# A change to a kernel

A Trainium2 kernel in raw Bass. Each change is traced through the code before it is run; then its result is given, and at the end why.

## The inputs

From the reference program:

~~~python
kernel_name = 'mk_gnn_resnorm_d2_gnn_r8_07e23e'
~~~

The reference program's inputs, by name, type and shape:

~~~text
x: float32 [6250, 128]
src: int32 [100000]
dst: int32 [100000]
edge_attr_16: float32 [100000, 16]
L0_gnn_Wl: float32 [3, 128, 128]
L0_gnn_bl: float32 [3, 128]
L0_gnn_Wr: float32 [3, 128, 128]
L1_gnn_Wf: float32 [128, 272]
L1_gnn_bf: float32 [128]
L1_gnn_Ws: float32 [128, 272]
L1_gnn_bs: float32 [128]
L1_gnn_bn_gamma: float32 [128]
L1_gnn_bn_beta: float32 [128]
L1_gnn_ln_gamma: float32 [128]
L1_gnn_ln_beta: float32 [128]
~~~

## The kernel

This version passes the check below. Parts that the changes do not touch are left out, as marked.

~~~python
import concourse.bass as bass
from concourse import mybir
from concourse.alu_op_type import AluOpType as ALU
from contextlib import ExitStack
P = 128
N = 6250
E = 100000
F = 128
ED = 16
NW = -(-N // P)
NP = NW * P
QT = 4
NT = -(-E // (P * QT)) * QT
EP = NT * P
# ... lines 15 to 17 left out
NS = -(-(NT + NW - 1) // UB) * UB
NG = NS // G
NC = -(-NS // P)
# ... lines 21 to 24 left out
FA = F + 1
NQ = NT // QT
RQ = 12
SU = RQ * QT
AHEAD = 10
OHS = 4
RC = 7
SPAN = 12
KT = 256
GT = 10
NGR = -(-KT // GT)
KP = NGR * GT
ROWS = 8 * 14
CH = NT // ROWS
NTG = NT - KT
QG = NTG // QT
QD = -(-NGR // QT)
QL = QG + QD
IT = 7
TURNS = NGR
DTURNS = 9
PT = 2
DP = NGR // PT
NI1, NI2 = TURNS * IT, DTURNS * IT
NI = NI1 + NI2
LEAD, LEAD2 = NI1 - (QG + NW - 1), NI2 - (DP + NW - 1)
NIC = 2
# ... lines 52 to 65 stand in the diff
WOVEN = PAIRS_OF_TURNS * 2 + 1
LOOK = 2
COUNTS_AT = [2] * 10 + [3, 3, 2, 2]
COUNTS_LAST = [2, 3, 3, 2, 4, 3, 3]
SPLITS_AT = [[0], [1, 2], [3, 4], [5], [6]]
FIRST_SLOTS = 6
EA_TURNS = 16
EA_C = EP * ED // P // EA_TURNS
EA_GROUPS = [(0, 0), (0, 1), (0, 2), (1, 0), (1, 1), (1, 2), (2, 0), (2, 1)]
PAD = 1 << 20
EPS = 1e-5
# ... lines 77 to 83 stand in the diff
    ACT = mybir.ActivationFunctionType
    X = mybir.AxisListType.X
    ctx = ExitStack()
    with ctx:
        def sb(name, shape, dt=f32):
# ... lines 89 to 93 left out
        def every_partition(row, n):
            return bass.AP(row.tensor, row.offset, [[0, P], [1, n]])
# ... lines 96 to 98 left out
        dst_sorted = dram("dst_sorted", (NT, P), i32)
# ... lines 100 to 109 left out
        dense_dram = dram("dense_dram", (NGR * P, FA))
        counts_dram = dram("counts_dram", (NGR * P, NW * P), bf16)
        shared = sb("shared", [P, NW * F + UB * 2 * F])
        x_sb = shared[:, 0:NW * F]
        acc = sb("acc", [P, NW * FA])
# ... lines 115 to 117 left out
        dlo = sb("dlo", [P, NC * P])
        regs = sb("regs", [1, 3 * NC * P], i32)
        q_regs = sb("q_regs", [1, 6 * NIC * P], i32)
        srcT_sb = sb("srcT_sb", [P, NT], i32)
# ... lines 122 to 125 left out
        iota = sb("iota", [P, P])
# ... lines 127 to 140 left out
        q_ring = shared[:, NW * F + UB * 2 * F - RC * QT * 2 * F:NW * F + UB * 2 * F]
        msg = shared[:, 0:SU * FA].rearrange("p (u f) -> p u f", f=FA)
        idx = sb("idx", [P, SU], i32)
        work = sb("work", [P, 9728])
        hr = work[:, 0:896].rearrange("p (u f) -> p u f", f=F)
        hT = work[:, 896:1792].rearrange("p (u f) -> p u f", f=F)
        def hr_of(it):
            return work[:, bass.ds(it % 2 * 6272, CW * F)].rearrange("p (u f) -> p u f", f=F)
        h_two = [work[:, k * 896:(k + 1) * 896].rearrange("p (u f) -> p u f", f=F) for k in range(2)]
        h_all = pq[:, 0:NW * F].rearrange("p (w f) -> p w f", f=F)
# ... lines 151 to 162 stand in the diff
        part_sum, part_sq = work[:, 6400:6400 + P], work[:, 6528:6528 + P]
        x1c = work[:, 5376:6272].rearrange("p (u f) -> p u f", f=F)
        oh = work[:, 0:2048].rearrange("p (g t f) -> p g t f", g=GB, t=G)
        ohT = work[:, 2048:3072].rearrange("p (g t f) -> p g t f", g=2, t=G)
        pre = work[:, 3072:5120].rearrange("p (g t f) -> p g t f", g=2, t=G)
        lg = work[:, 5120:7168].rearrange("p (g t f) -> p g t f", g=2, t=G)
        gates = work[:, 7168:8192].rearrange("p (t f) -> p t f", t=G)
        mm = work[:, 8192:9216].rearrange("p (g t f) -> p g t f", g=2, t=G)
        ea_sb = sb("ea_sb", [P, RC * QT * P], bf16)
        f_oh = sb("f_oh", [P, P])
        src_c = ea_sb[:, 0:2 * NTG].bitcast(i32)
        cell_cols = ea_sb[:, 2 * NTG:2 * NTG + 6 * KP].bitcast(f32).rearrange("p (v k) -> p v k", v=3)
# ... lines 175 to 181 stand in the diff
        yp_sh = shared[:, Y_AT:Y_AT + (NW - IN_PQ) * YB // 2].bitcast(bf16)
        def y_parts(w, n):
            a, w_ = (yp_pq, w) if w < IN_PQ else (yp_sh, w - IN_PQ)
            return a[:, w_ * YB:(w_ + n) * YB].rearrange("p (u f) -> p u f", f=YB)
        c_at = [0]
        def scratch(n, rows=ROWS, dt=f32):
            t_ = shared[0:rows, c_at[0]:c_at[0] + n]
            c_at[0] += n
            assert c_at[0] <= NW * F + UB * 2 * F
            return t_ if dt == f32 else t_.bitcast(dt)
        dn_i, sn_i = scratch(CH * P, dt=i32), scratch(CH * P, dt=i32)
        hi_i, lo_i = scratch(CH * P, dt=i32), scratch(CH * P, dt=i32)
        assert c_at[0] >= FIRST_SLOTS * QT * FA
        sn_f, dn_f = scratch(CH * P), scratch(CH * P)
        cell_n, lo_f = scratch(CH * P), scratch(CH * P)
        iota_n = scratch(NTG, P)
# ... lines 198 to 212 left out
        perms = [pq[0:ROWS, 2400 + k * (NTG + KP):2400 + (k + 1) * (NTG + KP)] for k in range(4)]
        perms += [work[0:ROWS, at_:at_ + NTG + KP] for at_ in (3584, 6328, 8320)]
        assert 2400 + 4 * (NTG + KP) <= NW * F
# ... lines 216 to 225 left out
        def two(t_, c, a, b):
            o = c % 2 * (2 * CW)
            return t_[:, o + (0 if a else CW):o + (2 * CW if b else CW)]
# ... lines 229 to 231 left out
        at = [0]
        def part(n, dt=f32):
            v = pq[:, at[0]:at[0] + n]
            at[0] += n
            return v if dt == f32 else v.bitcast(dt)
        d_nat = part(NT + 1, i32)
        d_f = part(NT + 1)
        junk = part(NT)
        edge_row = work[:, 4480:4480 + NT].bitcast(i32)
        d_win = work[:, 5376:5376 + NT // 2].bitcast(bf16)
# ... lines 242 to 245 left out
        assert at[0] <= r_off and NC * P == 896
# ... lines 247 to 249 left out
        NB = NW + 1
# ... lines 251 to 283 left out
        ps = ctx.enter_context(nc.psum_tensor("ps", [P, 8, 512], f32))
# ... lines 285 to 310 left out
        s_ea = [sem(f"s_ea{g}") for g in range(RC)]
        s_load = [sem(f"s_load{q}") for q in range(RC)]
        s_piece = [sem(f"s_piece{p_}") for p_ in range(2)] + s_ea[RC - 2:RC]
# ... lines 314 to 349 left out
        def _(sp):
# ... lines 351 to 353 left out
            for name in FROM_ONE:
                sp.sem_inc(s[name], 3 if name == "counts_put" else 1)
# ... lines 356 to 374 left out
            with sp.If(unsorted > 0):
                sp.wait_ge(s["srcT_in"], 16)
                sp.wait_ge(s["nat_in"], 32)
                for p_, (from_dst, from_src, from_ea) in enumerate((
                        (dst, src, ea), (low_dst.rearrange("e o -> (e o)"), low_src.rearrange("e o -> (e o)"), low_ea))):
                    if p_:
                        sp.wait_ge(s["f_scattered"], NT * 48)
                    with sp.Fori(0, NT) as t:
                        sp.wait_ge(s["f_free"], t + (p_ * NT + 1))
# ... lines 384 to 388 left out
                sp.wait_ge(s["f_scattered"], 2 * NT * 48)
# ... lines 390 to 434 left out
            def sage_quads(layer):
                def quad(it, q, done):
# ... lines 437 to 445 left out
                    sp.wait_ge(s_quad[q], it * 64 + (layer * (QG // RQ) + 1) * 64)
                    sp.sem_inc(s["landed"], 1)
                def turn(it):
                    n = RQ if not isinstance(it, int) or it == 0 else RQ - AHEAD
                    first = it * RQ + (4 * NIC * P + AHEAD - RQ)
# ... lines 451 to 498 left out
            def give_indices(q, at):
                sp.dma_start(idx[:, q * QT:(q + 1) * QT], srcT_sb[:, bass.ds(at, QT)]).then_inc(s_load[q], 16)
            def give_edges(q, at):
                sp.dma_start(ea_sb[:, q * QT * P:(q + 1) * QT * P], ea_parts[:, bass.ds(at, QT * P)]).then_inc(s_ea[q], 16)
            def conv_quad(m, q, first, last):
                if not (first and q < 2):
                    sp.wait_ge(s_ea[(q - 2) % RC], (m if q < 2 else m + 1) * 16 + ea_given((q - 2) % RC))
                    sp.sem_inc(s["ea_landed"], 1)
                    sp.wait_ge(s_quad[(q - 2) % RC], (m if q < 2 else m + 1) * (QT * 16) + SAGE_LANDED)
# ... lines 508 to 535 left out
            for q in (RC - 2, RC - 1):
                sp.wait_ge(s_ea[q], NQ // RC * 16 + ea_given(q))
                sp.sem_inc(s["ea_landed"], 1)
                sp.wait_ge(s_quad[q], NQ // RC * QT * 16 + SAGE_LANDED)
# ... lines 540 to 555 left out
            sp.dma_start(out[last + nfull * P:N, :], hr[0:rest, nfull, :]).then_inc(s["o_written"], 16)
            sp.wait_ge(s["o_written"], 16 * (NCH + 1))
        @block.gpsimd
        def _(pool):
# ... lines 560 to 575 left out
            gp.affine_select(out=mask[:, :], in_=mask[:, :], compare_op=ALU.is_gt, fill=0.0,
                             base=N - (NW - 1) * P, pattern=[[0, P]], channel_multiplier=-1).then_inc(s["const"], 1)
# ... lines 578 to 582 left out
            with pool.If(unsorted > 0):
                for p_, (to_dst, to_src, to_ea) in enumerate(((low_dst, low_src, low_ea), (fb_dst, fb_src, fb_ea))):
                    with pool.Fori(0, NT) as t:
                        pool.wait_ge(s["f_pos"], t + (p_ * NT + 1))
# ... lines 587 to 591 left out
                        pool.wait_ge(s["f_scattered"], t * 48 + (p_ * NT + 1) * 48)
# ... lines 593 to 599 left out
            def sage_gathers(layer):
                def gathers(it, q):
                    pool.wait_ge(s_idx[q], it * 16 + index_given(q, layer * (QG // RQ) + 1))
# ... lines 603 to 609 left out
                if layer == 0:
                    first = FIRST_SLOTS * QT
                    pool.wait_ge(s["chosen"], 9)
                    gp.memset(msg[:, 0:first, F:FA], 1.0).then_inc(s["ones_col"], 1)
# ... lines 614 to 617 left out
                    gp.memset(msg[:, first:SU, F:FA], 1.0).then_inc(s["ones_col"], 1)
# ... lines 619 to 634 left out
            with pool.Fori(0, NQ // RC) as m:
                for q in range(RC):
                    pool.wait_ge(s_load[q], m * 16 + (GIVEN + (32 if q < FIRST_LOADS else 16)))
                    pool.wait_ge(s["slot_free"], m * RC + q + 1)
# ... lines 639 to 644 left out
        def _(pe):
# ... lines 646 to 680 left out
            with pe.If(unsorted > 0):
                for p_, bins in enumerate((P, NB)):
                    pe.wait_ge(s["cnt"], 2 + p_)
                    te.matmul(ps[:, 6, 0:bins], lhsT=ones[:, :], rhs=f_less[:, 0:bins], start=True, stop=True).then_inc(s["S"], 1)
                    with pe.Fori(0, NT) as t:
                        pe.wait_ge(s["f_onehot"], t + (p_ * NT + 1))
# ... lines 687 to 690 left out
            te.matmul(iota_ps, lhsT=ident[:, :], rhs=iota[:, :], start=True, stop=True).then_inc(s["tables_put"], 1)
# ... lines 692 to 695 left out
            half = NTG // 2
# ... lines 697 to 702 left out
            for c in range(CH):
                te.matmul(ps[:, 6, 0:KP], lhsT=column(cell_n, c), rhs=perms[c][:, NTG:NTG + KP], start=c == 0, stop=c == CH - 1)
                last = te.matmul(ps[:, 7, 100:100 + KP], lhsT=column(lo_f, c), rhs=perms[c][:, NTG:NTG + KP], start=c == 0, stop=c == CH - 1)
# ... lines 706 to 745 left out
            def sage_sums(layer):
# ... lines 747 to 751 left out
                def load_turn(it):
                    pe.reg_load(t_regs, q_regs[0:1, bass.ds(it * IT, IT)])
                    pe.reg_load(g_regs, q_regs[0:1, bass.ds(it * IT + NIC * P, IT)])
                    for i in range(IT):
                        pe.reg_alu(q_needed[i], t_regs[i], 1, ALU.max)
                        if layer:
                            pe.reg_alu(q_needed[i], q_needed[i], layer * QG, ALU.add)
                    return [pe.snap(r, min_val=0, max_val=(RQ - 1) * QT * FA) for r in g_regs]
# ... lines 760 to 771 stand in the diff
                    pe.wait_ge(s["landed"], q_needed[i])
                    for u in range(QT):
                        last = te.matmul(ps[:, SUM_BANKS[i], 0:FA], lhsT=oh4[:, OH_SLOTS[i], u, :],
                                         rhs=shared[:, bass.ds(place + u * FA, FA)], start=u == 0, stop=u == QT - 1)
                    last.then_inc(s["summed"], 1)
                def multiply(it):
                    pe.wait_ge(s["counts_put"], it * (GT * 2) + (layer * KP + GT) * 2 + 3)
                    pe.wait_ge(s["reduced"], it + (layer * NGR + 1))
                    pe.wait_ge(s["y_split"], NCH)
                    for w in range(NW):
                        last = te.matmul(ps[:, DENSE_BANK, 0:YB - 1], lhsT=counts[:, w, :], rhs=y_parts(w, 1)[:, 0, 0:YB - 1],
                                         start=w == 0, stop=w == NW - 1)
                    last.then_inc(s["multiplied"], 1)
                def multiply_piece(it, p_):
                    pe.wait_ge(s_piece[p_], it * 16 + ((layer - 1) * NGR + layer * tails(p_) + 1) * 16)
                    if p_ == 0:
                        pe.wait_ge(s["reduced"], it + (layer * NGR + 1))
                    pe.wait_ge(s["y_split"], layer * NCH + -(-PIECES[p_][1] // CW))
                    for w in range(*PIECES[p_]):
                        last = te.matmul(ps[:, DENSE_BANK, 0:YB - 1], lhsT=counts[:, w, :], rhs=y_parts(w, 1)[:, 0, 0:YB - 1],
                                         start=w == 0, stop=w == NW - 1)
                    last.then_inc(s["counted"], 1)
                def load_pairs(turn):
                    pe.reg_load(d_regs, q_regs[0:1, bass.ds(turn * IT + (NIC * P + NI1), IT)])
                    return [pe.snap(r, min_val=0, max_val=(NGR - PT) * FA) for r in d_regs]
                def pair_item(turn, i, place):
                    pe.wait_ge(s["counts_put"], turn * IT + (pairs_added(layer) + i + 1 - sum_back(i)))
                    pe.wait_ge(s["cells"], turn * IT + (KP + layer * (NI2 + LOOK) + i + 1))
                    for u in range(PT):
                        last = te.matmul(ps[:, DENSE_BANK + SUM_BANKS[i], 0:FA], lhsT=oh_pair[:, SUM_BANKS[i], u, :],
                                         rhs=work[:, bass.ds(place + u * FA, FA)], start=u == 0, stop=u == PT - 1)
                    last.then_inc(s["multiplied"], 1)
                def pairs_ready():
                    pe.wait_ge(s["reduced"], (layer + 1) * NGR + 1)
                    pe.wait_ge(s_piece[0], (layer * (NGR + 1) + 1) * 16)
                def counts_before(m, position, counts_at):
                    for k in range(sum(counts_at[0:position]), sum(counts_at[0:position + 1])):
                        count(m * (3 * GT), k, k % CSLOT)
                if layer:
# ... lines 811 to 819 left out
                    for i in range(IT):
                        item(WOVEN - 1, i, places[i])
                        for group, p_ in {0: ((0, 0), (0, 1)), 1: ((0, 2), (0, 3)), 3: ((1, 0), (1, 1)), 4: ((1, 2), (1, 3))}.get(i, ()):
                            multiply_piece(NGR - 2 + group, p_)
                else:
                    with pe.Fori(0, PAIRS_OF_TURNS) as m:
                        for half_ in range(2):
                            places = load_turn(m * 2 + half_)
                            for i in range(IT):
                                counts_before(m, half_ * IT + i, COUNTS_AT)
# ... lines 830 to 833 left out
                    for i in range(IT):
                        counts_before(PAIRS_OF_TURNS, i, COUNTS_LAST)
# ... lines 836 to 853 left out
            def sage_layer(layer):
                sage_sums(layer)
                pe.wait_ge(s["added_items"], (layer + 1) * NI1 + OHS)
                pe.wait_ge(s["counts_put"], pairs_added(layer + 1))
# ... lines 858 to 896 left out
            pe.wait_ge(s["counts_put"], pairs_added(3))
# ... lines 898 to 1018 left out
        def _(act):
            sc = nc.scalar
            a3_ = acc[:, :].rearrange("p (w f) -> p w f", f=FA)
# ... lines 1022 to 1028 left out
            def first_copy(it):
# ... lines 1030 to 1032 left out
                sc.copy(y_staged(it % 2), ps_first(it % 2)[:, 0:CW, :]).then_inc(s["prod_act"], 2)
            def first_res_copy(it):
                act.wait_ge(s["r0"], it + 1)
                sc.copy(chunk(res, it, F), ps_first((NCH + it) % 2)[:, 0:CW, :]).then_inc(s["prod_dve"], 2)
# ... lines 1037 to 1051 left out
            def parts_stored(n):
                act.wait_ge(s["ea_written"], n * (16 * len(EA_GROUPS)) + 16 * (len(EA_GROUPS) + NGR))
# ... lines 1054 to 1060 left out
            def sage_counts(layer):
# ... lines 1062 to 1072 left out
                    act.wait_ge(s["permuted"], 4)
                elif layer == 1:
                    act.wait_ge(s["rowsf"], 1)
                for c in range(2):
                    read_y(c)
# ... lines 1078 to 1089 stand in the diff
                    alone(act)
                    act.dma_start(dense_dram[bass.ds(it * P, P), :], dense_st[slot]).then_inc(s["dense_sent"], 16)
                def attributes(it, half_, step):
                    if step == 0:
                        if not isinstance(it, int) or it > 0:
# ... lines 1095 to 1102 left out
                def store_counts(it):
                    act.wait_ge(s["counts_put"], it * (GT * 2) + (GT * 2 + 3))
                    alone(act)
                    act.dma_start(counts_dram[bass.ds(it * P, P), :], counts.rearrange("p h r -> p (h r)")).then_inc(s["ea_written"], 16)
                def load_piece(it, p_):
                    a, b = PIECES[p_]
                    act.dma_start(counts[:, a:b, :].rearrange("p h r -> p (h r)"), counts_dram[bass.ds(it * P, P), a * P:b * P])\
                        .then_inc(s_piece[p_], 16)
                def group(m, j):
# ... lines 1112 to 1115 left out
                    for k in range(GT):
                        evict(m * (3 * GT), j * GT + k, k)
# ... lines 1118 to 1122 left out
                def next_piece(g, p_):
                    act.wait_ge(s["counted"], g * len(PIECES) + (pieces_used(layer) + p_ + 1))
# ... lines 1125 to 1142 left out
                if layer == 0:
# ... lines 1144 to 1150 left out
                    send(NGR - 1, 1)
                    act.wait_ge(s["multiplied"], NGR + 1)
                    act.wait_ge(s["ea_written"], NGR * 16)
                else:
                    act.wait_ge(s["ea_written"], NGR * 16)
# ... lines 1156 to 1174 left out
                    act.wait_ge(s["counted"], pieces_used(layer + 1))
                act.wait_ge(s["dense_sent"], (layer + 1) * (NGR * 16) + 1)
                alone(act)
                act.dma_start(dense_in.rearrange("p (u f) -> p u f", f=FA), dense_dram.rearrange("(u p) f -> p u f", p=P)).then_inc(s_piece[0], 16)
# ... lines 1179 to 1189 left out
            for layer in range(2):
# ... lines 1191 to 1198 left out
                for it in range(NCH):
# ... lines 1200 to 1204 left out
                    sc.copy(y_staged(it % 2, 0, 4), ps_first(it % 2)[:, 0:4, :]).then_inc(s["prod_act"], 2)
# ... lines 1206 to 1211 left out
            def inverse_deviation(k, n, ve_, rs_, used):
# ... lines 1213 to 1215 left out
                sc.activation(rs_[:, :], ve_[:, :], ACT.Ln).then_inc(s["rs_" + k], 1)
                act.wait_ge(s["rs_" + k], n * 2 + 1)
                sc.activation(rs_[:, :], rs_[:, :], ACT.Exp, scale=-0.5).then_inc(s["rs_" + k], 1)
# ... lines 1219 to 1230 left out
            def copy_x1(it):
                act.wait_ge(s["x1_p"], it * 4 + 1)
                for k, wins in enumerate(QUADS):
                    act.wait_ge(s["x1_tr"], it * 2 + k + 1 + 1)
                    sc.copy(hT[:, wins[0]:wins[-1] + 1, :], ps_tr[:, wins[0]:wins[-1] + 1, :]).then_inc(s["x1_copied"], 1)
# ... lines 1236 to 1253 left out
            def conv_step(j, slot):
                g = j - 2
                if ok(g):
# ... lines 1257 to 1260 left out
                    sc.activation(log_, pre[:, slot % 2, :, :], ACT.Abs).then_inc(s["absd"], 1)
                if ok(j - 3):
                    act.wait_ge(s["spd"], j - 3 + 2)
                    sc.activation(gates[:, :, 0:F], gates[:, :, 0:F], ACT.Exp, scale=-1.0).then_inc(s["sigd"], 1)
                if ok(g):
                    act.wait_ge(s["absd"], g + 1)
                    sc.activation(log_, log_, ACT.Exp, scale=-1.0).then_inc(s["expd"], 1)
# ... lines 1268 to 1270 left out
                    sc.activation(ps_log, log_, ACT.Ln, bias=1.0).then_inc(s["logd"], 1)
                if ok(j):
                    act.wait_ge(s["oh_tr"], j + 1)
                    act.wait_ge(s["pre_ready"], j + 3)
                    sc.copy(ohT[:, slot % 2, :, :], ps_ohT).then_inc(s["oh_copied"], 1)
# ... lines 1276 to 1287 left out
            sc.copy(ln_col[:, :], ps[:, 2, 0:2 * P:P]).then_inc(s["ln_put"], 1)
# ... lines 1289 to 1294 left out
            sc.activation(small[:, 1, :], small[:, 0, :], ACT.Ln).then_inc(s["bv_rs"], 1)
            act.wait_ge(s["bv_rs"], 1)
            sc.activation(small[:, 1, :], small[:, 1, :], ACT.Exp, scale=-0.5).then_inc(s["bv_rs"], 1)
# ... lines 1298 to 1320 left out
        def _(dve):
# ... lines 1322 to 1324 left out
            def link(ins):
                chain[0] += 1
                ins.then_inc(s["dve"], 1)
                dve.wait_ge(s["dve"], base_chain[0] + chain[0])
# ... lines 1329 to 1332 left out
            def row(r, a=0, b=NB):
# ... lines 1334 to 1347 left out
            v.tensor_scalar(first_below, w128[:, :], d_f[:, 0:1], None, ALU.is_gt).then_inc(s["compared"], 1)
            link(v.tensor_tensor(junk, d_f[:, 1:NT + 1], d_f[:, 0:NT], ALU.subtract))
            link(v.tensor_reduce(sch[:, TK, 0:1], junk, X, ALU.min))
            v.tensor_scalar(sch[:, S0, NB:NB + 1], sch[:, TK, 0:1], 0.0, None, ALU.is_lt).then_inc(s["cnt"], 1)
# ... lines 1352 to 1378 left out
            with dve.If(unsorted > 0):
                f0 = s["f_counted"]
                n_f = 0
                for p_, bins in enumerate((P, NB)):
# ... lines 1383 to 1398 left out
                    if p_:
                        v.tensor_copy(row(S_, 0, NB), ps[:, 6, 0:NB]).then_inc(f0, 1)
# ... lines 1401 to 1405 left out
                    with dve.Fori(0, NT) as t:
                        dve.wait_ge(s["fl"], t * 48 + (p_ * NT + 1) * 48)
# ... lines 1408 to 1415 left out
                        v.tensor_scalar(f_oh[:, 0:bins], iota[:, 0:bins], fcol[:, 1:2], None, ALU.is_equal)\
                            .then_inc(s["f_onehot"], 1)
                        dve.wait_ge(s["f_rank"], t + (p_ * NT + 1))
# ... lines 1419 to 1425 left out
            assert chain[0] == n_before
            def of_tile(t_):
                return t_.unsqueeze(2).to_broadcast([ROWS, CH, P])
# ... lines 1429 to 1441 left out
            link(v.tensor_scalar(t_fit, t_fit, float(SPAN), None, ALU.is_lt))
# ... lines 1443 to 1446 left out
            link(v.tensor_scalar(cell_n, cell_n, float(SPAN), None, ALU.mult))
# ... lines 1448 to 1452 left out
            v.scalar_tensor_tensor(out=t_sel, in0=t_incl, scalar=KT + 0.5, in1=t_fit, op0=ALU.is_lt, op1=ALU.mult)
            link(v.tensor_tensor(t_excl, t_incl, t_fit, ALU.subtract))
            link(v.tensor_scalar(t_excl, t_excl, float(KT), None, ALU.min))
# ... lines 1456 to 1461 left out
            for c in range(CH):
                v.tensor_scalar(perms[c][:, 0:NTG], iota_n[0:ROWS, :], t_pos[:, c:c + 1], None, ALU.is_equal)
                v.tensor_scalar(perms[c][:, NTG:NTG + KP], iota_n[0:ROWS, 0:KP], t_rank[:, c:c + 1], None, ALU.is_equal).then_inc(s["chosen"], 1)
            dve.wait_ge(s["permuted"], 2)
            link(v.tensor_copy(src_c.rearrange("p (h k) -> p h k", h=2), ps[:, 4:6, 0:NTG // 2]))
# ... lines 1467 to 1469 left out
            link(v.tensor_reduce(t_group, groups27, X, ALU.add))
            link(v.scalar_tensor_tensor(out=t_rem, in0=t_group, scalar=-float(GT), in1=t_rank, op0=ALU.mult, op1=ALU.add))
            for c in range(CH):
                v.tensor_scalar(row_is[:, c, :], row_div[0:ROWS, :], t_rem[:, c:c + 1], None, ALU.is_equal)
                for k, by in enumerate((t_sel, t_first, t_last)):
# ... lines 1475 to 1483 stand in the diff
            link(v.tensor_copy(row(T_W), schi[:, 1, 0:NB]))
            link(v.scalar_tensor_tensor(out=row(O_W), in0=row(T_W), scalar=-float(P), in1=row(S_), op0=ALU.mult, op1=ALU.add))
            for c in range(CH):
                for k, by in enumerate((t_excl, t_sel)):
                    last = v.tensor_scalar(before_is[:, c, k, :], sch[0:ROWS, T_W, 0:NB], t_id[:, c:c + 1], by[:, c:c + 1], ALU.is_equal, ALU.mult)
            link(last)
            dve.wait_ge(s["permuted"], 4)
            link(v.tensor_copy(dstT_sb[:, 0:NTG].rearrange("p (h k) -> p h k", h=2), ps[:, 4:6, 0:NTG // 2]))
# ... lines 1492 to 1497 left out
            v.tensor_copy(dstT_sb[:, NTG:NTG + 28], v_dst)
            link(v.tensor_tensor(less, v_dst.unsqueeze(1).to_broadcast([P, NB, 28]), w128[:, 0:NB].unsqueeze(2).to_broadcast([P, NB, 28]), ALU.is_lt))
            link(v.tensor_reduce(v_cnt, less, X, ALU.add))
            dve.wait_ge(s["permuted"], 6)
            link(v.scalar_tensor_tensor(out=row(S_G), in0=ps[:, 7, 100:150], scalar=-float(P), in1=row(S_), op0=ALU.mult, op1=ALU.add))
            link(v.tensor_tensor(row(O_W), row(O_W), ps[:, 7, 150:200], ALU.mult))
            link(v.tensor_tensor(row(S_G), row(S_G), row(O_W), ALU.subtract))
            step()
            def schedule(shift, n, k, S_):
                v.tensor_copy(schi[:, 0, 0:NB], row(S_))
                link(v.tensor_scalar(row(AF), row(S_), -1.0, None, ALU.add))
                v.tensor_copy(schi[:, 1, 0:NB], row(AF))
                link(v.memset(row(ONE), 1.0))
                link(v.tensor_single_scalar(schi[:, 2:4, 0:NB], schi[:, 0:2, 0:NB], shift, ALU.arith_shift_right))
                v.tensor_copy(row(AF), schi[:, 2, 0:NB])
                link(v.tensor_copy(row(BF), schi[:, 3, 0:NB]))
                link(v.tensor_tensor(row(NN, 0, NW), row(BF, 1, NB), row(AF, 0, NW), ALU.subtract))
                link(v.tensor_scalar(row(NN, 0, NW), row(NN, 0, NW), 1.0, 1.0, ALU.add, ALU.max))
                link(v.tensor_tensor_scan(row(C50, 1, NB), row(ONE, 0, NW), row(NN, 0, NW), 0.0, ALU.mult, ALU.add))
                link(v.tensor_tensor(row(D50), row(AF), row(C50), ALU.subtract))
                link(v.tensor_tensor(row(DD, 0, NW), row(D50, 1, NB), row(D50, 0, NW), ALU.subtract))
                link(v.tensor_tensor(cover[:, 0:n, :], row(C50, 1, NB).unsqueeze(1).to_broadcast([P, n, NW]),
                                     k[:, 0:n].unsqueeze(2).to_broadcast([P, n, NW]), ALU.is_le))
                v.tensor_reduce(sch[:, WK, 0:n], cover[:, 0:n, :], X, ALU.add)
                link(v.tensor_tensor(cover_d[:, 0:n, :], cover[:, 0:n, :],
                                     row(DD, 0, NW).unsqueeze(1).to_broadcast([P, n, NW]), ALU.mult))
# ... lines 1524 to 1528 left out
            def part_of(k, parts, tiles, first, lead):
                link(v.tensor_scalar(q_t, q_t, float(parts - 1), 0.0, ALU.min, ALU.max))
                v.tensor_scalar(mix[k][:, 0, :], q_t, 1.0, None, ALU.add)
                v.tensor_scalar(mix[k][:, 2, :], q_t, float(tiles), float(first), ALU.mult, ALU.add)
                v.scalar_tensor_tensor(out=mix[k][:, 3, :], in0=q_w, scalar=float(P), in1=lead, op0=ALU.mult, op1=ALU.add)
                v.tensor_scalar(mix[k][:, 4, :], q_w, float(NW - 1), float(FA), ALU.min, ALU.mult)
# ... lines 1535 to 1540 left out
                link(v.tensor_scalar(mix[k][:, 1, :], mix[k][:, 1, :], float(tiles * FA), None, ALU.mult))
            schedule(9, NIC, k_item, S_G)
            part_of(0, QG, QT, 0, k_lead[:, :])
            link(v.tensor_tensor(covers, kcol1[:, :].unsqueeze(2).to_broadcast([P, NIC, NW]),
                                 row(AF, 0, NW).unsqueeze(1).to_broadcast([P, NIC, NW]), ALU.subtract))
            link(v.tensor_tensor(covers, covers, row(NN, 0, NW).unsqueeze(1).to_broadcast([P, NIC, NW]), ALU.min))
# ... lines 1547 to 1550 left out
            link(v.tensor_copy(row(S_D), ps[:, 7, 200:200 + NB]))
# ... lines 1552 to 1555 left out
            part_of(1, DP, PT, NTG, k_lead[:, :])
            link(v.tensor_scalar(k_item[:, :], kcol[:, 0:NIC], float(NI1) - 0.5, None, ALU.is_gt))
# ... lines 1558 to 1567 left out
            link(v.tensor_tensor(covers, kcol1[:, :].unsqueeze(2).to_broadcast([P, NIC, NW]),
                                 row(AF, 0, NW).unsqueeze(1).to_broadcast([P, NIC, NW]), ALU.subtract))
            link(v.tensor_tensor(covers, covers, row(NN, 0, NW).unsqueeze(1).to_broadcast([P, NIC, NW]), ALU.min))
# ... lines 1571 to 1574 left out
            link(v.tensor_scalar(sch[:, TK, 0:NC], sch[:, TK, 0:NC], float(NT - 1), 0.0, ALU.min, ALU.max))
# ... lines 1576 to 1582 left out
            conv_turns = cover[:, 0:NC, 0:NQ // RC]
            link(v.tensor_tensor(conv_turns, conv_turn_at.unsqueeze(1).to_broadcast([P, NC, NQ // RC]),
                                 tabf[:, 2, :].unsqueeze(2).to_broadcast([P, NC, NQ // RC]), ALU.is_le))
            link(v.tensor_reduce(tabf[:, 1, :], conv_turns, X, ALU.add))
            v.scalar_tensor_tensor(out=tabf[:, 1, :], in0=tabf[:, 1, :], scalar=-float(RC * QT), in1=sch[:, TK, 0:NC],
# ... lines 1588 to 1594 left out
            dve.wait_ge(s["tables_put"], 3)
            link(v.tensor_copy(w_of[:, :], ps[:, 6, 0:NIC * P]))
            dve.wait_ge(s["tables_put"], 4)
            v.tensor_copy(tabT, ps[0:3 * NC, 5, P:2 * P]).then_inc(s["tabT"], 1)
            dve.wait_ge(s["r0"], NCH)
# ... lines 1600 to 1608 stand in the diff
            a_regs = [dve.alloc_register(f"dve_a{i}") for i in range(IT)]
            b_regs = [dve.alloc_register(f"dve_b{i}") for i in range(IT)]
            f_regs = [dve.alloc_register(f"dve_f{i}") for i in range(IT)]
            c_regs = [dve.alloc_register(f"dve_c{i}") for i in range(IT)]
            e_regs = [dve.alloc_register(f"dve_e{i}") for i in range(G)]
            quad_needed = dve.alloc_register("dve_q")
            def load_slots(g):
# ... lines 1616 to 1618 left out
                return [dve.snap(r, min_val=0, max_val=RC * QT - 1) for r in e_regs]
# ... lines 1620 to 1649 left out
            def onehots(layer, k, column, slot):
                v.scalar_tensor_tensor(out=oh4[:, slot, :, :], in0=(iota_ps if layer else iota[:, :]).unsqueeze(1).to_broadcast([P, QT, P]),
                                       scalar=w_of[:, bass.ds(k, 1)],
                                       in1=dstT_sb[:, bass.ds(column, QT)].unsqueeze(2).to_broadcast([P, QT, P]),
                                       op0=ALU.add, op1=ALU.is_equal).then_inc(s["onehots"], 1)
            def load_columns(first, n):
                dve.reg_load(c_regs[0:n], q_regs[0:1, bass.ds(first, n)])
                return [dve.snap(r, min_val=0, max_val=(QL - 1) * QT) for r in c_regs[0:n]]
            def build(layer, n, k, slot):
                t_ = tile_slots[slot]
# ... lines 1660 to 1671 stand in the diff
                else:
                    dve.wait_ge(s["permuted"], 7)
                alone(dve)
                for w in (0, IN_PQ):
                    v.memset(y_parts(w, IN_PQ if w == 0 else NW - IN_PQ)[:, :, 3 * F:3 * F + 1], 1.0)
            def split_y(layer, c):
                dve.wait_ge(s["y_in"], (layer * NCH + c + 1) * 16)
                if c == 0 and not layer:
                    v.memset(counts[:, :, GT * SPAN:P], 0.0)
# ... lines 1681 to 1687 left out
            def reduce_group(layer, it, slot):
                if layer:
                    dve.wait_ge(s["counted"], it * len(PIECES) + (pieces_used(layer) + len(PIECES)))
                else:
                    dve.wait_ge(s["multiplied"], it + 2)
                if layer:
                    dve.wait_ge(s["dense_sent"], it * 16 + ((layer * NGR - 2) * 16 + 1))
                elif not isinstance(it, int) or it > 2:
                    dve.wait_ge(s["dense_sent"], it * 16 - 31)
                v.tensor_copy(dense_st[slot][:, F:FA], ps[:, DENSE_BANK, 3 * F:3 * F + 1])
                v.tensor_reduce(dense_st[slot][:, 0:F], ps[:, DENSE_BANK, 0:3 * F].rearrange("p (k f) -> p f k", f=F), X, ALU.add)\
                    .then_inc(s["reduced"], 1)
            def load_turn(it):
                dve.reg_load(a_regs, q_regs[0:1, bass.ds(it * IT + 3 * NIC * P, IT)])
                sums = [dve.snap(r, min_val=0, max_val=(NW - 1) * FA) for r in a_regs]
                return sums, load_columns(it * IT + (2 * NIC * P + OHS - 1), IT)
            def add_item(layer, it, i, sums, columns):
                dve.wait_ge(s["summed"], it * IT + (layer * NI1 + i + 1))
                dve.wait_ge(s["added_items"], it * IT + (layer * NI1 + i + OHS))
                a = acc[:, bass.ds(sums[i], FA)]
                v.tensor_tensor(a, a, ps[:, SUM_BANKS[i], 0:FA], ALU.add).then_inc(s["added_items"], 1)
                onehots(layer, it * IT + (i + OHS - 1), columns[i], OH_SLOTS[(i + OHS - 1) % IT])
            def pair_onehots(layer, turn, i, column):
                slot = SUM_BANKS[i % IT]
                v.scalar_tensor_tensor(out=oh_pair[:, slot, :, :], in0=(iota_ps if layer else iota[:, :]).unsqueeze(1).to_broadcast([P, PT, P]),
                                       scalar=w_of[:, bass.ds(turn * IT + (NI1 + i), 1)],
                                       in1=dstT_sb[:, bass.ds(column, PT)].unsqueeze(2).to_broadcast([P, PT, P]),
                                       op0=ALU.add, op1=ALU.is_equal).then_inc(s["cells"], 1)
            def first_pairs(layer):
                if not layer:
                    dve.wait_ge(s["counted"], 2 * KP)
# ... lines 1719 to 1721 left out
            def load_pairs(turn):
                dve.reg_load(b_regs, q_regs[0:1, bass.ds(turn * IT + (3 * NIC * P + NI1), IT)])
                dve.reg_load(f_regs, q_regs[0:1, bass.ds(turn * IT + (2 * NIC * P + NI1 + LOOK), IT)])
                return ([dve.snap(r, min_val=0, max_val=(NW - 1) * FA) for r in b_regs],
                        [dve.snap(r, min_val=0, max_val=(QL - 1) * QT) for r in f_regs])
            def add_pair(layer, turn, i, sums, columns):
                dve.wait_ge(s["multiplied"], turn * IT + (NGR + 1 + layer * NI2 + i + 1))
                dve.wait_ge(s["counts_put"], turn * IT + (pairs_added(layer) + i))
                a = acc[:, bass.ds(sums[i], FA)]
                v.tensor_tensor(a, a, ps[:, DENSE_BANK + SUM_BANKS[i], 0:FA], ALU.add).then_inc(s["counts_put"], 1)
                pair_onehots(layer, turn, i + LOOK, columns[i])
            def builds_before(m, position, counts_at):
                for k in range(sum(counts_at[0:position]), sum(counts_at[0:position + 1])):
                    build(0, m * (3 * GT), k, k % CSLOT)
            def counting_turns(m, first=False):
                for half_ in range(2):
                    it = m * 2 + half_
                    sums, columns = load_turn(it)
                    for i in range(IT):
                        at = half_ * IT + i
# ... lines 1742 to 1759 left out
            def pair_of_turns(layer, m):
                for half_ in range(2):
                    it = m * 2 + half_
                    sums, columns = load_turn(it)
                    for i in range(IT):
                        at = half_ * IT + i
# ... lines 1766 to 1775 left out
            def sage_adds(layer):
# ... lines 1777 to 1798 left out
                def both(b, residual=None):
                    sums, columns = load_turn(b + WOVEN)
                    p_sums, p_columns = load_pairs(b)
                    for i in range(IT):
                        dve.wait_ge(s["counts_put"], b * IT + (pairs_added(layer) + i))
# ... lines 1804 to 1814 left out
            def conv_columns():
# ... lines 1816 to 1821 left out
                v.tensor_copy(dlo[:, :], ps_rows[:, 0:NC, :].rearrange("p c e -> p (c e)")).then_inc(s["dlo_ready"], 1)
            def inverse_counts(layer):
                dve.wait_ge(s["added_items"], (layer + 1) * NI1 + OHS)
                dve.wait_ge(s["counts_put"], pairs_added(layer + 1))
# ... lines 1826 to 2010 left out
            v.tensor_scalar(small[:, 0, :], small[:, 3, :], 1.0 / N, EPS, ALU.mult, ALU.add).then_inc(s["bv_var"], 1)
# ... lines 2012 to 2084 left out
~~~

## The check

Each version is built for the chip and then run in the instruction-level simulator with its race detector on. The run must end, and the outputs must be finite and agree with the reference within bounds. A version can fail by a data race, a semaphore race, a deadlock, NaN or inf, wrong values, a read of memory that it has not written, or a refusal by the build. The simulator fills memory that was never written with NaN and refuses most reads of bytes that still belong to an earlier tile. The race detector takes semaphore waits and drains, with what follows from them, as order. Queue order serves between TensorE's matmuls and transposes, except in the row-tile case below; on another engine it does not order a compute instruction's write after an earlier compute instruction's read, whatever the distance. It also counts as data races, when nothing orders them, two engines on one PSUM bank and 32-partition quadrant, reads included; two matmuls from different row tiles of one tiling mode into one bank and quadrant; and two Pool instructions in which different Q7 cores both read or both write the same 16 partitions, the cores being counted from each operand's start partition. A wait on an engine's compute instruction covers its earlier compute instructions. Most reads of SBUF or PSUM bytes last written under another tensor's name are refused, padding included.

## Change 1, to the kernel above

~~~diff
--- before.py
+++ after.py
@@ -52,14 +52,15 @@
 OH_SLOTS = [0, 1, 2, 3, 0, 1, 2]
 SUM_BANKS = [0, 1, 2, 0, 1, 2, 1]
 DENSE_BANK, COUNT_BANKS = 3, ((4, 5), (6, 7))
-HI = (25, 24)
-CELLS = [h * SPAN for h in HI]
-OFFSET = 150
+HALF = (NW + 1) // 2
+CELLS = NW * SPAN
+MIDDLE, EXACT = CELLS // 2, 256
+FAR = CELLS - MIDDLE - EXACT
 BIG = 16384
 YB = 386
 IN_PQ = 28
 CSLOT = 6
-SLOT_E = P + sum(CELLS)
+SLOT_E = P + CELLS
 NS_ROWS = 84
 PIECES = [(0, 13), (13, 25), (25, 37), (37, 49)]
 PAIRS_OF_TURNS = (NGR - 2) // 3
@@ -77,7 +78,7 @@
 assert EP * ED == P * EA_TURNS * EA_C and EA_TURNS < TURNS and QG % RQ == 0 and NI + OHS <= NIC * P and QD <= RQ
 assert WOVEN + DTURNS == TURNS and PAIRS_OF_TURNS * 3 + 2 == NGR and PAIRS_OF_TURNS * 2 == EA_TURNS and NGR % PT == 0
 assert LEAD > 0 and LEAD2 > 0 and QG * QT + KT == NT and CH * ROWS == NT and NI1 % IT == 0 and TURNS % 2 == 0 and DTURNS > NCH
-assert NT - 1 - (N - 1) // SPAN >= KT and 3 * GT % CSLOT == 0 and sum(COUNTS_AT) == 3 * GT and sum(COUNTS_LAST) == 2 * GT and sum(HI) == NW and QD * QT + QG * QT <= NT
+assert NT - 1 - (N - 1) // SPAN >= KT and 3 * GT % CSLOT == 0 and sum(COUNTS_AT) == 3 * GT and sum(COUNTS_LAST) == 2 * GT and HALF * 2 == NW + 1 and HALF * SPAN <= 512 and 0 < FAR < 128 and QD * QT + QG * QT <= NT
 assert NW == CW * NCH and EP == P * NT
 def build_gnn(nc, x, xT, src, dst, srcT, ea, eaT, w0, bl, blT, w1, we, b1, bn, out):
     f32, i32, bf16 = mybir.dt.float32, mybir.dt.int32, mybir.dt.bfloat16
@@ -151,12 +152,13 @@
         Y_STAGE, Q_STAGE = 1792, 1792
         oh4 = work[:, 6328:6328 + OHS * QT * P].rearrange("p (h u f) -> p h u f", h=OHS, f=P)
         counts = work[:, 0:NW * P // 2].bitcast(bf16).rearrange("p (h r) -> p h r", r=P)
-        dense_st = [work[:, 3136 + k * FA:3136 + (k + 1) * FA] for k in range(3)]
+        counts_two = work[:, 0:HALF * P].bitcast(bf16).rearrange("p (b h r) -> p b h r", b=2, r=P)
+        dense_st = [work[:, at_:at_ + FA] for at_ in (HALF * P, HALF * P + FA, 9450)]
         dense_in = work[:, 0:NGR * FA]
         oh_pair = work[:, 8376:8376 + 3 * PT * P].rearrange("p (h u f) -> p h u f", h=3, f=P)
         EA_AT = 3584
         y_again = [work[:, EA_AT + k * CW * F:EA_AT + (k + 1) * CW * F].rearrange("p (u f) -> p u f", f=F) for k in range(2)]
-        iota_c = work[:, 9450:9450 + CELLS[0] // 2].bitcast(bf16)
+        iota_c = dlo[:, 0:CELLS // 2].bitcast(bf16)
         tmp = work[:, 3584:4480].rearrange("p (u f) -> p u f", f=F)
         relu_T = work[:, 4480:5376].rearrange("p (u f) -> p u f", f=F)
         ident2 = work[:, 6272:6272 + P]
@@ -175,7 +177,7 @@
         tile_slots = [work[:, 8376 + k * (SLOT_E // 2):8376 + (k + 1) * (SLOT_E // 2)].bitcast(bf16) for k in range(3)]
         tile_slots += [work[:, 5376 + k * (SLOT_E // 2):5376 + (k + 1) * (SLOT_E // 2)].bitcast(bf16) for k in range(2)]
         tile_slots.append(ea_sb[:, 2 * NTG + 6 * KP:2 * NTG + 6 * KP + SLOT_E])
-        assert 8376 + 3 * (SLOT_E // 2) <= 9450 and 5376 + 2 * (SLOT_E // 2) <= 6328 and len(tile_slots) == CSLOT and 2 * NTG + 6 * KP + SLOT_E <= RC * QT * P and 3136 + 3 * FA <= EA_AT and NGR * FA <= EA_AT
+        assert 8376 + 3 * (SLOT_E // 2) <= 9450 and 5376 + 2 * (SLOT_E // 2) <= 6328 and len(tile_slots) == CSLOT and 2 * NTG + 6 * KP + SLOT_E <= RC * QT * P and HALF * P + 2 * FA <= EA_AT and NGR * FA <= EA_AT
         Y_AT = RQ * QT * FA
         assert Y_AT + (NW - IN_PQ) * YB // 2 <= NW * F + UB * 2 * F and IN_PQ * YB // 2 <= NW * F and IN_PQ % CW == 0
         yp_pq = pq[:, 0:IN_PQ * YB // 2].bitcast(bf16)
@@ -760,12 +762,11 @@
                 def count(n, k, slot):
                     t_ = tile_slots[slot]
                     pe.wait_ge(s["cells"], n + (layer * KP + k + 1))
-                    at = P
+                    pe.wait_ge(s["counts_put"], n * 2 + ((layer * KP + k) * 2 + 1))
                     for h in range(2):
-                        pe.wait_ge(s["counts_put"], n * 2 + ((layer * KP + k) * 2 + h))
-                        te.matmul(ps[:, COUNT_BANKS[k % 2][h], 0:CELLS[h]], lhsT=t_[:, 0:P], rhs=t_[:, at:at + CELLS[h]], start=True, stop=True)\
+                        at = P + h * HALF * SPAN
+                        te.matmul(ps[:, COUNT_BANKS[k % 2][h], 0:(HALF - h) * SPAN], lhsT=t_[:, 0:P], rhs=t_[:, at:at + (HALF - h) * SPAN], start=True, stop=True)\
                             .then_inc(s["counted"], 1)
-                        at += CELLS[h]
                 def item(it, i, place):
                     pe.wait_ge(s["added_items"], it * IT + (layer * NI1 + i + OHS + 1 - sum_back(i)))
                     pe.wait_ge(s["onehots"], it * IT + (layer * (NI1 + OHS - 1) + i + 1))
@@ -1078,12 +1079,10 @@
                 if layer == 0:
                     act.wait_ge(s["y_split"], 1)
                 def evict(n, k, row):
-                    first = 0
-                    for h in range(2):
-                        act.wait_ge(s["counted"], n * 2 + ((layer * KP + k) * 2 + h + 1))
-                        sc.copy(counts[:, first:first + HI[h], row * SPAN:(row + 1) * SPAN],
-                                ps[:, COUNT_BANKS[k % 2][h], 0:CELLS[h]].rearrange("p (h r) -> p h r", r=SPAN)).then_inc(s["counts_put"], 1)
-                        first += HI[h]
+                    act.wait_ge(s["counted"], n * 2 + ((layer * KP + k) * 2 + 2))
+                    b0 = COUNT_BANKS[k % 2][0]
+                    both_halves = counts_two[:, :, :, row * SPAN:(row + 1) * SPAN]
+                    sc.copy(both_halves, ps[:, b0:b0 + 2, 0:HALF * SPAN].rearrange("p b (h r) -> p b h r", r=SPAN)).then_inc(s["counts_put"], 2)
                 def send(it, slot):
                     act.wait_ge(s["reduced"], it + (layer * NGR + 2))
                     act.wait_ge(s["dense_sent"], it * 16 + (layer * NGR * 16 + 1))
@@ -1475,9 +1474,12 @@
                     last = v.tensor_scalar(group_is[:, c, k, :], iota[0:ROWS, 0:28], t_group[:, c:c + 1], by[:, c:c + 1], ALU.is_equal, ALU.mult)
             link(last)
             dve.wait_ge(s["permuted"], 3)
-            v.tensor_scalar(cell_cols[:, 0, :], ps[:, 6, 0:KP], -float(OFFSET), None, ALU.add)
-            v.tensor_scalar(cell_cols[:, 1, :], ps[:, 6, 0:KP], -float(CELLS[0] + OFFSET), None, ALU.add)
-            link(v.tensor_scalar(cell_cols[:, 2, :], ps[:, 7, 100:100 + KP], -float(OFFSET), None, ALU.add))
+            v.tensor_copy(cell_cols[:, 2, :], ps[:, 7, 100:100 + KP])
+            link(v.tensor_scalar(cell_cols[:, 0, :], ps[:, 6, 0:KP], -float(MIDDLE), None, ALU.add))
+            link(v.tensor_scalar(cell_cols[:, 1, :], cell_cols[:, 0, :], float(EXACT), -(EXACT + 0.5), ALU.is_gt, ALU.mult))
+            link(v.tensor_tensor(cell_cols[:, 1, :], cell_cols[:, 1, :], cell_cols[:, 0, :], ALU.add))
+            link(v.tensor_scalar(cell_cols[:, 0, :], cell_cols[:, 0, :], -float(EXACT), EXACT + 0.5, ALU.is_lt, ALU.mult))
+            link(v.tensor_tensor(cell_cols[:, 0, :], cell_cols[:, 0, :], cell_cols[:, 1, :], ALU.add))
             step()
             link(v.tensor_copy(schi[:, 0, 0:NB], row(S_)))
             link(v.tensor_single_scalar(schi[:, 1, 0:NB], schi[:, 0, 0:NB], 7, ALU.arith_shift_right))
@@ -1600,9 +1602,12 @@
             v.memset(acc[:, :], 0.0).then_inc(s["acc_clear"], 1)
             dve.wait_ge(s["tab_back"], 64)
             dve.wait_ge(s["acc_clear"], 1)
-            link(v.tensor_scalar(iota_c[:, 0:P], iota[:, :], -float(OFFSET), None, ALU.add))
-            v.tensor_scalar(iota_c[:, P:2 * P], iota[:, :], float(P - OFFSET), None, ALU.add)
-            link(v.tensor_scalar(iota_c[:, 2 * P:CELLS[0]], iota[:, 0:CELLS[0] - 2 * P], float(2 * P - OFFSET), None, ALU.add))
+            low = MIDDLE - EXACT
+            v.tensor_scalar(iota_c[:, 0:low], iota[:, 0:low], -(low - 0.5), None, ALU.add)
+            for c in range(low, MIDDLE + EXACT + 1, P):
+                n = min(P, MIDDLE + EXACT + 1 - c)
+                v.tensor_scalar(iota_c[:, c:c + n], iota[:, 0:n], float(c - MIDDLE), None, ALU.add)
+            link(v.tensor_scalar(iota_c[:, MIDDLE + EXACT + 1:CELLS], iota[:, 0:FAR - 1], 0.5, None, ALU.add))
             dve.wait_ge(s["loads"], LOADS * 16)
             w_regs = [dve.alloc_register("dve_w")]
             a3 = acc[:, :].rearrange("p (w f) -> p w f", f=FA)
@@ -1660,12 +1665,8 @@
                 if not isinstance(n, int) or layer * KP + n + k >= CSLOT:
                     dve.wait_ge(s["counted"], n * 2 + ((layer * KP + k - CSLOT) * 2 + 2))
                 col = n + k
-                v.tensor_scalar(t_[:, 0:P], iota_c[:, 0:P], cell_cols[:, 2, bass.ds(col, 1)], None, ALU.is_equal)
-                at = P
-                for h in range(2):
-                    last = v.tensor_scalar(t_[:, at:at + CELLS[h]], iota_c[:, 0:CELLS[h]], cell_cols[:, h, bass.ds(col, 1)], None, ALU.is_equal)
-                    at += CELLS[h]
-                last.then_inc(s["cells"], 1)
+                v.tensor_scalar(t_[:, 0:P], iota_c[:, MIDDLE:MIDDLE + P], cell_cols[:, 2, bass.ds(col, 1)], None, ALU.is_equal)
+                v.tensor_scalar(t_[:, P:SLOT_E], iota_c, cell_cols[:, 0, bass.ds(col, 1)], None, ALU.is_equal).then_inc(s["cells"], 1)
             def ready_to_split(layer):
                 if layer:
                     dve.wait_ge(s["res_kept"], layer * NCH * 2)
~~~

### Trace

1. Hunks in order.
 - Constants: `HALF`=(49+1)//2=25, `CELLS`=49*12=588, `MIDDLE`=294, `EXACT`=256, `FAR`=38. `SLOT_E`=128+588=716, the old 128+300+288.
 - Assert: `HI` sum replaced by `HALF` checks.
 - Views: new `counts_two`, `dense_st` moved, `iota_c` moved from `work` to `dlo`.
 - Assert on `dense_st`.
 - PE `count`: one `counts_put` wait, bank widths 300 and 288.
 - ACT `evict`: one copy over two banks, `counts_put` +2.
 - DVE `cell_cols`: new encoding, five links.
 - DVE `iota_c`: new contents.
 - DVE `build`: two compares in place of three.

2. Sizes. NT=784, NTG=528, NGR=26, KP=260. The asserts give 25*2=50=NW+1, 300<=512 and 0<38<128, all true. `counts_two` is `work[:, 0:3200]`, 6400 bf16 = 2*25*128. Window w sits at b*3200+h*128 elements, which is w*128, so windows 0 to 48 coincide with `counts` (columns 0 to 3136). The fiftieth window is a pad, `work[3136:3200]`.

3. `dense_st` is at 3200, 3329 and 9450, 129 columns each. The first two end at 3458, below `EA_AT`=3584. The third ends at 9579 of 9728. Does the pad meet a dense slot? The first now starts at 3200, where the pad ends. Does slot 9450 meet tile slots? 8376+3*358=9450 exactly; `oh_pair` ends at 9144. The range is the one `iota_c` has vacated. No conflict in the printed lines.

4. `iota_c` in `dlo`: 294 fp32 columns of 896, 588 bf16. The bytes are written and read through one tensor, so the name rule holds. The printed other writer is `v.tensor_copy(dlo[:, :], ps_rows...)` in `conv_columns`. Could it land among layer-0 builds? Its call site is left out. The builds themselves are ordered before later work by `dve.wait_ge(s["counted"], 2 * KP)` in `first_pairs`: a `counted` increment follows PE's wait on `cells`, so all build reads are over by then. That closes write-after-read for anything following that wait.

5. `iota_c` values. `low`=38. Columns 0 to 37 hold c-37.5, that is -37.5 to -0.5. The loop visits c=38, 166, 294, 422, 550 with n=128, 128, 128, 128, 1 and stores c-294 from -256 to 256. The last write covers 551 to 587, 37 columns from `iota[:, 0:37]`, values 0.5 to 36.5. Is each exact in bf16? Integers to 256 need eight significant bits, and the halves below 38 need at most seven. Exact and all distinct. No column is left unwritten, and the final `link` waits on the same engine, covering the earlier writes.

6. `cell_cols`. With x=cell-294, row 1 = (x>256)*(-256.5)+x, and row 0 = (x<-256)*256.5 + row 1.
 - Cell 0: x=-294, giving -37.5, which is column 0.
 - Cell 37: x=-257, giving -0.5, column 37.
 - Cell 38: -256, column 38.
 - Cell 550: 256, column 550.
 - Cell 551: 257-256.5=0.5, column 551.
 - Cell 587: 36.5.
 An out-of-range cell 588 gives 37.5 and cell -1 gives -38.5; neither is present, so no false match appears. Every dependent instruction is a `link`. The unlinked first copy to row 2 is covered by the next link. Row 2 is now raw `lo`, compared with `iota_c[:, 294:422]` = 0 to 127. Correct.

7. `build`: `t_[:, P:SLOT_E]` is 588 wide and matches `iota_c`. One `cells` increment follows both writes, on the later instruction; a wait on it covers the earlier one. The `counted` wait for slot reuse is unchanged: slot k needs 2*(k-6)+2, both matmuls of tile k-6.

8. `count`. `counts_put` starts at 3 through `sp.sem_inc(s[name], 3 ...)`. Tile k reuses the banks of tile k-2, whose eviction raises the value to 3+2(k-1)=2k+1. The new wait is n*2+2k+1: tile 0 needs 1, tile 1 needs 3, tile 2 needs 5, tile 259 needs 519. It is met by eviction k-2 alone, with no cycle: evict k needs `counted` 2k+2, which tile k's two matmuls supply. The column starts are P and P+300, widths 300 and 288, ending at 716. Fine.

9. `counts_put` totals. Each eviction adds 2 at once instead of 1+1, so ten tiles add 20. `multiply` waits it*20+23, and `store_counts` the same; 3+20=23. Matches. Could a wait for an even value, formerly used for h=0, now be met early? Waits by `count` are odd only, and an increment of 2 comes after the whole copy.

10. `evict` operands. The input is `ps[:, b0:b0+2, 0:300]`, read as [128,2,25,12]; the output is bf16 in SBUF with the same dims. The Trainium skill's page of advanced details says TRN2 allows one instruction to read several PSUM banks, and its PSUM page lets ScalarE read PSUM. Collision: PE cannot write banks 4/5 for tile k+2 before the increment (step 8), and tile k+1 uses 6/7. Ordered.

11. Who wrote all the bytes read? Tile k's second matmul writes only columns 0 to 287 of bank 5 or 7, while the copy reads 0 to 299. For bank 7, `te.matmul(ps[:, 7, 100:100 + KP], ...)` wrote 100 to 359 before, over the partitions DVE then reads, so 288 to 299 are finite. For bank 5, the printed writers do not reach there: DVE reads `ps[:, 4:6, 0:264]` and `ps[0:3 * NC, 5, P:2 * P]`, columns up to 263. The pairs, 0 to 128, come later. `ps_first`, the transposes before the sort, and most of the matmuls at 646 to 702 are left out. Whether any covers bank 5, columns 288 to 299, cannot be read here. `ps_first` holds seven 128-column windows per buffer, 896 columns over two banks and two buffers. If one of its four banks is bank 5, a second bank of a pair is filled to column 383 and the tail is finite; if it lies only in 0 to 3, the tail is unwritten and the copy reads never-written PSUM.

12. Do stale finite values hurt? They land in `work[3136:3200]`, which is outside `counts`. `multiply`, `store_counts` and `load_piece` use only windows 0 to 48. `dense_in` later covers 0 to 3354, through a DMA on the ACT queue. Before it, ACT's wait on `dense_sent` at `(layer+1)*(NGR*16)+1` implies the last `reduced`, which implies `multiply`, which waited for all the evictions in `counts_put`. Ordered.

13. Is the pad a new hazard while a group is being evicted? Nothing printed reads it, and the repeated ACT writes go to distinct `row` columns inside a group. Between groups, `multiply`'s wait on `counts_put` and the group-start waits (1112 to 1115, left out) guard `counts` itself. The pad has no other reader.

14. Weighing. Arithmetic, semaphore counts, spaces and bank order all close. The riskiest new access is the twelve-column tail of bank 5 in the first eviction; no printed line settles it, and only an earlier write covering it makes it finite. The assert `HALF * 2 == NW + 1` and the padded `counts_two` contain the destination. The forecast leans to a pass, with a read of unwritten PSUM as the main alternative.

Verdict before the run: it passes the check (chance of passing: 62 in 100).

### Result

The version read memory that it had not written, or went out of bounds.

~~~text
RuntimeError: Attempt to read data for psum tensor ps (id: 1) accessed memory that's partially uninitialized
~~~

## Trying a fix

Step 11 found this fault: the message's psum tensor `ps` is likely the copy's source, whose columns 288 to 299 of bank 5 no second matmul writes. A repair must have each tile's own matmul write them; padding `CELLS` to 50 windows, 600 columns, does so without another instruction.

~~~diff
--- before.py
+++ after.py
@@ -54,5 +54,5 @@
 DENSE_BANK, COUNT_BANKS = 3, ((4, 5), (6, 7))
 HALF = (NW + 1) // 2
-CELLS = NW * SPAN
+CELLS = 2 * HALF * SPAN
 MIDDLE, EXACT = CELLS // 2, 256
 FAR = CELLS - MIDDLE - EXACT
@@ -154,5 +154,5 @@
         counts = work[:, 0:NW * P // 2].bitcast(bf16).rearrange("p (h r) -> p h r", r=P)
         counts_two = work[:, 0:HALF * P].bitcast(bf16).rearrange("p (b h r) -> p b h r", b=2, r=P)
-        dense_st = [work[:, at_:at_ + FA] for at_ in (HALF * P, HALF * P + FA, 9450)]
+        dense_st = [work[:, at_:at_ + FA] for at_ in (HALF * P, HALF * P + FA, 9468)]
         dense_in = work[:, 0:NGR * FA]
         oh_pair = work[:, 8376:8376 + 3 * PT * P].rearrange("p (h u f) -> p h u f", h=3, f=P)
@@ -178,5 +178,5 @@
         tile_slots += [work[:, 5376 + k * (SLOT_E // 2):5376 + (k + 1) * (SLOT_E // 2)].bitcast(bf16) for k in range(2)]
         tile_slots.append(ea_sb[:, 2 * NTG + 6 * KP:2 * NTG + 6 * KP + SLOT_E])
-        assert 8376 + 3 * (SLOT_E // 2) <= 9450 and 5376 + 2 * (SLOT_E // 2) <= 6328 and len(tile_slots) == CSLOT and 2 * NTG + 6 * KP + SLOT_E <= RC * QT * P and HALF * P + 2 * FA <= EA_AT and NGR * FA <= EA_AT
+        assert 8376 + 3 * (SLOT_E // 2) <= 9468 and 5376 + 2 * (SLOT_E // 2) <= 6328 and len(tile_slots) == CSLOT and 2 * NTG + 6 * KP + SLOT_E <= RC * QT * P and HALF * P + 2 * FA <= EA_AT and NGR * FA <= EA_AT
         Y_AT = RQ * QT * FA
         assert Y_AT + (NW - IN_PQ) * YB // 2 <= NW * F + UB * 2 * F and IN_PQ * YB // 2 <= NW * F and IN_PQ % CW == 0
@@ -766,5 +766,5 @@
                     for h in range(2):
                         at = P + h * HALF * SPAN
-                        te.matmul(ps[:, COUNT_BANKS[k % 2][h], 0:(HALF - h) * SPAN], lhsT=t_[:, 0:P], rhs=t_[:, at:at + (HALF - h) * SPAN], start=True, stop=True)\
+                        te.matmul(ps[:, COUNT_BANKS[k % 2][h], 0:HALF * SPAN], lhsT=t_[:, 0:P], rhs=t_[:, at:at + HALF * SPAN], start=True, stop=True)\
                             .then_inc(s["counted"], 1)
                 def item(it, i, place):
~~~

Both matmuls now write all 300 columns that the copy reads. `MIDDLE` becomes 300 and `FAR` 44; the table stays exact, with halves up to 43.5. `SLOT_E` is 728: slots end at 9468, 6104 and 3344, and the third dense slot at 9597, inside the range `iota_c` vacated. Remaining risks are left-out users of the twelve extra slot columns in `ea_sb` or of `dlo`, and a second fault behind the first. A pass is likelier. Chance of passing: 80 in 100.

The patched version passed the check.

The run confirms that the twelve tail columns were the fault: the patch cures it, since every matmul now writes what the copy reads. It was not run on a chip. It gives up nothing of the change and adds no order; each tile slot, each wide compare, each second matmul and the table `iota_c` grows by twelve columns. The run does not show which bank the message meant: the try names bank 5, but the patch fills the tail of bank 7 as well. The try's "must" is too strict: the two copies before the change read only what the matmuls write, and that version passed, though going back to them would give up the merge.

## Why change 1 failed

The deciding rule comes from the check: a copy may read only what has been written. Before the change the old copy read `0:CELLS[h]`, exactly the width of each matmul, so nothing depended on earlier writers.

By the printed code a chip would be spared: the tail lands in `work[:, 3136:3200]`, the pad window that no printed line uses before `dense_in` overwrites it. That is not run.

The trace in hindsight. Step 11 found the mismatch and left it open whether an earlier writer had covered bank 5. Step 14 forecast a pass although that question had not closed. No printed line writes bank 5 that far, and the printed reads of it before the first eviction stop at column 263.

Step 11 also took an earlier write as enough without considering `start=True`. The Trainium skill's PSUM page says that such a matmul clears the written bits of its whole 2 KiB bank, though not the data, which ScalarE can still read; on a chip an earlier write would therefore be enough for finite values. In the patched version each matmul writes the tail itself, so the question falls away.

Step 12 showed that the pad's value does no harm to the counts, which answers for the chip but not for a check that objects to the read itself.

To carry over. When two PSUM copies of unequal width are merged into one rectangular copy, compare its column range in each bank with what the producing matmul writes there, and find an earlier write for any surplus column; a harmless destination for the surplus columns does not make reading them acceptable to the check.
